# A change to a kernel

A Trainium2 kernel in raw Bass. Each change is traced through the code before it is run; then its result is given, and at the end why.

## The inputs

From the reference program:

~~~python
kernel_name = 'mk_seq_postln_d2_jaxref_r8_37ae21'
~~~

The reference program's inputs, by name, type and shape:

~~~text
L0_attn_x: float32 [4, 1024, 128]
L0_attn_t: float32 [512, 128]
L0_ffn_w_shared_in: float32 [128, 256]
L0_ffn_w_shared_out: float32 [128, 128]
L0_ffn_w1_shared: float32 [128, 256]
L0_ffn_w2: float32 [8, 128, 128]
L0_ffn_w_gate: float32 [128, 8]
L0_ffn_gate_bias: float32 [8]
L1_attn_phazor: float32 [128, 2]
L1_attn_phazor_init: float32 [128, 2]
L1_attn_last_conv_re: float32 [128]
L1_attn_last_conv_im: float32 [128]
L1_ffn_w_shared_in: float32 [128, 256]
L1_ffn_w_shared_out: float32 [128, 128]
L1_ffn_w1_shared: float32 [128, 256]
L1_ffn_w2: float32 [8, 128, 128]
L1_ffn_w_gate: float32 [128, 8]
L1_ffn_gate_bias: float32 [8]
~~~

## The kernel

This version passes the check below. Parts that the changes do not touch are left out, as marked.

~~~python
import numpy as np
import concourse.bass as bass
from concourse import mybir
from contextlib import ExitStack
F32 = mybir.dt.float32
BF16 = mybir.dt.bfloat16
ALU = mybir.AluOpType
ACT = mybir.ActivationFunctionType
AX = mybir.AxisListType
ADD, SUB, MUL = ALU.add, ALU.subtract, ALU.mult
P = 128
BATCH, TIME = 4, 1024
TAPS = 512
CHUNKS = TIME // P
WIDE = BATCH * P
HALF = WIDE // 2
GROUP = 512
TILES = GROUP // P
EXPERTS = 8
# ... lines 20 to 24 left out
HEADS = EXPERTS // 2
UNITS = 2 + 4 * TILES
SCALAR_PAIRS = (0, 1, 2, 3)
# ... lines 28 to 30 left out
def vector_pair(pair):
    return 2 + 2 * HEADS * sum(1 if p in SCALAR_PAIRS else 2 for p in range(pair))
def vector_ops(pair, half, tile):
    return vector_pair(pair) + 2 * HEADS * (half + 1) - 2 + tile + 1
def scalar_ops(pair, tile):
    return 2 * HEADS * SCALAR_PAIRS.index(pair) + HEADS * (tile + 1)
VECTOR_OPS = vector_pair(TILES)
SCALAR_OPS = 2 * HEADS * len(SCALAR_PAIRS)
# ... lines 39 to 67 left out
def constants():
# ... lines 69 to 71 left out
    return {
# ... lines 73 to 76 left out
        "rank": np.tile(np.arange(EXPERTS, 0, -1, dtype=np.float32), (P, 2 * TILES, 1)),
    }
def build(nc, d, out):
    ctx = ExitStack()
    with ctx:
        def sb(name, shape, dt=F32):
            return ctx.enter_context(nc.sbuf_tensor(name, shape, dt))
        def sem(name):
            return ctx.enter_context(nc.semaphore(name))
        xy = sb("xy", [P, CHUNKS, WIDE])
        y_all = xy[:].rearrange("p n (b c) -> p n b c", b=BATCH)
# ... lines 88 to 106 left out
        rank = sb("rank", [P, 2 * TILES, EXPERTS])
# ... lines 108 to 113 left out
        tok1 = sb("tok1", [P, 2, TILES, P])
        x1T = sb("x1T", [P, 2, GROUP])
        tok2 = sb("tok2", [P, 2, TILES, P])
        tok4 = late[0].rearrange("p (g t c) -> p g t c", g=2, t=TILES)
        x2T = sb("x2T", [P, 2, GROUP])
        y = [sb(f"y{l}", [P, 2, TILES, P]) for l in range(2)]
        part = sb("part", [P, 2, HEADS, 2, P])
# ... lines 121 to 125 left out
        NT = 2 * TILES
# ... lines 127 to 130 left out
        NB = [[sb(f"bn{i}_{g}", [P, TILES, 6]) for g in range(2)] for i in range(2)]
        SM = [[sb(f"sm{i}_{g}", [P, TILES, 2]) for g in range(2)] for i in range(2)]
        VE, NM, RS, SH, DM, QM, VR = ([[sb(f"{n}{i}_{g}", [P, TILES]) for g in range(2)] for i in range(2)]
                                      for n in ("ve", "nm", "rs", "shift", "dm", "qm", "vr"))
        stats1, sums1 = sb("stats1", [P, BATCH * NT, 6]), sb("sums1", [P, BATCH * NT, 2])
        nm1, dm1, qm1, vr1, ve1, rs1, sh1 = (sb(n, [P, BATCH, NT])
# ... lines 137 to 140 left out
        phazor, phazor_init, last = sb("phazor", [P, 2]), sb("phazor_init", [P, 2]), sb("last", [P, 2])
# ... lines 142 to 148 left out
        t_ps = [ps[6], ps[7]]
        to_tok, to_ch, route_ps = ps[0], ps[1], ps[0]
        o_ps = [ps[2], ps[3], ps[4], ps[5]]
        def hidden_ps(unit, odd):
            if unit % 2 == 0:
                return ps[6], ps[7]
            first = (2 * odd + 2 * (unit == 1)) % 4
            return o_ps[first], o_ps[first + 1]
        x_loaded = [[sem(f"x_loaded{h}_{n}") for n in range(CHUNKS)] for h in range(2)]
        t_loaded, param_loaded = sem("t_loaded"), sem("param_loaded")
        fwd_loaded = [sem(f"fwd_loaded{i}") for i in range(3)]
        inv_loaded, const_loaded = sem("inv_loaded"), sem("const_loaded")
        weights_loaded = [sem(f"weights_loaded{l}") for l in range(2)]
        set_up = sem("set_up")
        dve_t, fwd_step = sem("dve_t"), [sem(f"fwd_step{h}") for h in range(2)]
        fwd_scaled = sem("fwd_scaled")
        t_block, x_block, t_kept = sem("t_block"), sem("x_block"), sem("t_kept")
        dve_t0 = sem("dve_t0")
        products, spectra, z_block, z_kept = sem("products"), sem("spectra"), sem("z_block"), sem("z_kept")
        dve_inv, pool_inv = sem("dve_inv"), sem("pool_inv")
        pool_col, pool_tab, dve_tab = sem("pool_col"), sem("pool_tab"), sem("dve_tab")
# ... lines 170 to 175 stand in the diff
        gate_done, up_done, silu_done, h_done = (sem(n) for n in ("gate_done", "up_done", "silu_done", "h_done"))
        o_ready, combined, weighed, part_added, y_done = (
            sem(n) for n in ("o_ready", "combined", "weighed", "part_added", "y_done"))
        driven, scanned, turned, added = sem("driven"), sem("scanned"), sem("turned"), sem("added")
        summed = sem("summed")
        tok4_free = [sem(f"tok4_free{g}") for g in range(2)]
        x_dram = d["L0_attn_x"].rearrange("b (n p) c -> p n b c", p=P)
        out_dram = out.rearrange("b (g n p) c -> p b g n c", p=P, g=2)
        T_DVE = ["delta", "re3", "V3", "A", "re1", "re5", "C", "V1", "V5", "Em", "Ep", "Fm", "Fp", "re2", "re4",
                 "k0", "k6"]
        FWD = ["d06", "E", "d24", "D", "s15", "d15", "A", "B", "H", "F", "re1", "re5", "C", "G", "V1", "V5",
               "re3", "V3", "Em", "Ep", "Fm", "Fp", "V2", "V4", "re2", "re4", "k0", "k6"]
        INV_DVE = ["a", "rm", "cc", "sm", "t2", "r", "g", "v", "u", "gv", "m", "s", "um", "o", "q", "t1", "y3",
                   "f", "w", "y2", "y4", "qr", "qm", "y1", "y5", "y7"]
        INV_POOL = ["aR", "p", "e", "ep", "y0", "y6"]
        U_READY = {1: "V1", 5: "V5", 3: "V3", 2: "re2", 4: "re4", 0: "k6"}
        def after(steps, name):
            return steps.index(name) + 1
        GATE_STEPS = 19
        LN_STEPS, LN1_STEPS = TILES + 5, NT + 5
        def s_next(i):
# ... lines 197 to 199 left out
        def ch_use(i):
            if isinstance(i, int) and i == 0:
                return {1: (2, 3), 2: (4, 5), 3: (6, 7)}
            if isinstance(i, int) and i == BATCH - 1:
# ... lines 204 to 206 left out
        def norm_number(norm, b, g):
            return {2: (0, b * 4 + g), 3: (0, b * 4 + 2 + g), 4: (1, b * 2 + g + AHEAD)}[norm]
        def early(n):
            return isinstance(n, int) and n < 2
        def double_tables(engine, queue, done, steps, j):
            n, tmp = 1 << j, table_tmp
            r, i_ = powers[:, j, 0:1], powers[:, j, 1:2]
            def tick(ins):
                steps.append(0)
                ins.then_inc(done, 1)
            if steps:
                queue.wait_ge(done, len(steps))
# ... lines 219 to 222 left out
            queue.wait_ge(done, len(steps))
            tick(engine.tensor_tensor(cosT[:, n:2 * n], cosT[:, n:2 * n], tmp[:, 0:n], SUB))
            tick(engine.tensor_tensor(sinT[:, n:2 * n], sinT[:, n:2 * n], tmp[:, 512:512 + n], ADD))
        def forward_transform(engine, queue, half, part):
            tt, scaled = engine.tensor_tensor, []
            def stt(out, a, factor, b, op0, op1):
                if half == 0:
                    return engine.scalar_tensor_tensor(out, a, factor, b, op0, op1)
                k = {0: 0, 1: 1, 2: 4, 3: 6}[part] + len(scaled)
# ... lines 232 to 242 left out
            if part == 0:
# ... lines 244 to 254 left out
            if part == 1:
# ... lines 256 to 266 left out
            if part == 2:
# ... lines 268 to 275 left out
            if part == 3:
# ... lines 277 to 289 left out
        def _(sp):
            sp.dma_start(t_in, d["L0_attn_t"].rearrange("(n p) c -> p n c", p=P)).then_inc(t_loaded, 16)
            for half in range(2):
                b = 2 * half
                for n in (0, 6, 2, 4, 1, 5, 3, 7):
                    sp.dma_start(y_all[:, n, b:b + 2], x_dram[:, n, b:b + 2]).then_inc(x_loaded[half][n], 16)
                if half == 0:
                    sp.dma_start(fwd[:, 2:4], d["fwd"][:, 2:4]).then_inc(fwd_loaded[1], 16)
                    sp.dma_start(fwd[:, 0:5:4], d["fwd"][:, 0:5:4]).then_inc(fwd_loaded[2], 16)
                    sp.dma_start(inv[:], d["inv"]).then_inc(inv_loaded, 16)
                l, w = half, f"L{half}_ffn_"
                sp.dma_start(w_sin[l][:], d[w + "w_shared_in"]).then_inc(weights_loaded[l], 16)
                sp.dma_start(w_rin[l][:], d[w + "w1_shared"]).then_inc(weights_loaded[l], 16)
                sp.dma_start(w_sout[l][:], d[w + "w_shared_out"]).then_inc(weights_loaded[l], 16)
                sp.dma_start(w_exp[l][:], d[w + "w2"].rearrange("e h c -> h e c")).then_inc(weights_loaded[l], 16)
                sp.dma_start(w_gate[l][:], d[w + "w_gate"]).then_inc(weights_loaded[l], 16)
                sp.dma_start(bias[l][:], d[w + "gate_bias"].partition_broadcast(P)).then_inc(weights_loaded[l], 16)
            for g in range(2):
                sp.sem_inc(tok4_free[g], 16)
            sp.sem_inc(dve_ln[1], AHEAD * LN_STEPS)
            sp.sem_inc(pool_ln[1], AHEAD * 3)
            sp.sem_inc(normed[1], AHEAD)
# ... lines 312 to 317 stand in the diff
            store(BATCH - 1)
            for g in range(2):
                sp.wait_ge(tok4_free[g], 16 * (BATCH + 1))
        @block.tensor
        def _(pe):
            mm = nc.tensor.matmul
            def filter_block(i):
                k = ORDER[i]
                if i >= 2:
                    pe.wait_ge(t_kept, i - 1)
                for o in range(2):
                    for q in range(2):
                        last = mm(t_ps[i % 2][:, o * P:(o + 1) * P], fwd[:, k, 2 * o + q, :], t_u[:, k, q, :],
                                  start=(q == 0), stop=(q == 1))
                last.then_inc(t_block, 1)
            def forward_block(half, i):
                k = ORDER[i]
                pe.wait_ge(fwd_step[half], after(FWD, U_READY[k]))
                if half == 1 and i == 0:
                    pe.wait_ge(combined, VECTOR_OPS)
                    pe.wait_ge(weighed, SCALAR_OPS)
                if i >= 3:
                    pe.wait_ge(products, 24 * half + 4 * (i - 2))
                for o in range(2):
                    for q in range(2):
                        last = mm(x_ps[i % 3][o], fwd[:, k, 2 * o + q, :], u[k][q], start=(q == 0), stop=(q == 1))
                last.then_inc(x_block, 1)
            def inverse_block(half, i):
# ... lines 346 to 353 left out
                for o in range(2):
                    for q in range(2):
                        last = mm(x_ps[i % 3][o], inv[:, k, 2 * o + q, :], spec[k][q], start=(q == 0), stop=(q == 1))
                last.then_inc(z_block, 1)
            def channels(norm, b, g):
                if norm == 1:
                    use = g if isinstance(b, int) and b == 0 else ch_use(b - 1)[1][g]
                else:
                    use = ch_use(b)[norm][g]
                if norm == 1:
                    pe.wait_ge(normed1, b * 2 + g + 1)
                else:
                    stage, n = norm_number(norm, b, g)
                    pe.wait_ge(normed[stage], n + 1)
                if not (isinstance(use, int) and use == 0):
                    pe.wait_ge(ch_copied, use)
                for t in range(TILES):
                    last = nc.tensor.transpose(to_ch[:, t * P:(t + 1) * P], (tok1, tok2, tok3)[norm - 1][:, g, t, :],
                                               ident[:])
                last.then_inc(ch_ready, 1)
            def to_tokens(zT, g, ready, count, read, value):
                pe.wait_ge(ready, count)
                pe.wait_ge(read, value)
                for t in range(TILES):
                    last = nc.tensor.transpose(to_tok[:, t * P:(t + 1) * P], zT[:, g, t * P:(t + 1) * P], ident[:])
                last.then_inc(tok_ready, 1)
            def logits(s, l, xT, use, read=None, value=None):
# ... lines 381 to 383 left out
                for t in range(2 * TILES):
                    last = mm(route_ps[:, t * EXPERTS:(t + 1) * EXPERTS],
                              xT[:, t // TILES, (t % TILES) * P:(t % TILES + 1) * P], w_gate[l][:],
                              start=True, stop=True)
                last.then_inc(logits_done, 1)
            def unit_read(n, u):
                pair, half, tile = (u - 2) // 4, (u - 2) // 2 % 2, u % 2
                if u < 2:
                    pe.wait_ge(combined, n * VECTOR_OPS + u + 1)
                elif half == 1 and pair in SCALAR_PAIRS:
                    pe.wait_ge(weighed, n * SCALAR_OPS + scalar_ops(pair, tile))
                else:
                    pe.wait_ge(combined, n * VECTOR_OPS + vector_ops(pair, half, tile))
            def hidden(s, l, xT, unit, use, last=None, odd=False):
# ... lines 398 to 401 left out
                if unit == 2 or unit == 0 and not (isinstance(s, int) and s == 0):
                    pe.wait_ge(h_done, s * 4 + unit - 1)
                elif kind == 1 and isinstance(last, str) and last == "spectra":
# ... lines 405 to 407 left out
                elif kind == 1 and isinstance(last, str):
                    pe.wait_ge(h_done, s * 4 + unit - 3)
                elif kind == 1 and last is not None:
                    unit_read(last, UNITS - 5 + unit)
                    unit_read(last, UNITS - 4 + unit)
                elif kind == 1:
                    pe.wait_ge(z_kept, 12 if isinstance(s, int) and s == 0 else 24)
                mm(gate_ps[:], w[:, 0:P], xT[:, g, :], start=True, stop=True).then_inc(gate_done, 1)
                mm(up_ps[:], w[:, P:2 * P], xT[:, g, :], start=True, stop=True).then_inc(up_done, 1)
            def experts(s, l, odd, hooks, after=None):
# ... lines 418 to 427 left out
                for g in range(2):
                    o = bank(unit)
                    for t in range(TILES):
                        last = mm(o[:, t * P:(t + 1) * P], h_shared[l][:, g, t * P:(t + 1) * P], w_sout[l][:],
                                  start=True, stop=True)
                    last.then_inc(o_ready, 1)
                    unit += 1
                for pair in range(TILES):
                    if pair in hooks:
                        hooks[pair]()
                    for half in range(2):
                        w = w_exp[l][:, half * HEADS:(half + 1) * HEADS, :].rearrange("p e c -> p (e c)")
                        for tile in range(2):
                            g, t = pair // 2, 2 * (pair % 2) + tile
# ... lines 442 to 444 left out
            def tokens3(i, g, s):
                if g == 0:
                    to_tokens(zT, 0, added, i * 2 + 1, dve_gate, s * GATE_STEPS + 1)
                else:
                    to_tokens(zT, 1, added, i * 2 + 2, normed[0], norm_number(3, i, 0)[1] + 1)
            def experts0(i):
                experts(s_next(i), 0, True, {0: lambda: channels(3, i, 0), 2: lambda: channels(3, i, 1)})
                logits(s_next(i) + 1, 1, x3T, ch_use(i)[3][1] + 1, normed[0], norm_number(3, i, 1)[1] + 1)
            def start():
# ... lines 454 to 458 left out
                for unit in range(4):
                    hidden(1, 0, x1T, unit, ch_use(0)[1][1] + 1, last="spectra")
# ... lines 461 to 468 left out
            def body(i, more=True):
                ch = ch_use(i)
                for unit in range(4):
                    hidden(s_mid(i), 1, x3T, unit, i * 6 + 2, last=s_mid(i) - 1, odd=True)
                    if unit == 1:
                        channels(2, i, 0)
                if more:
                    channels(1, i + 1, 0)
                    for unit in range(4):
                        hidden(s_next(i), 0, x1T, unit, ch[1][unit // 2] + 1, last="hidden", odd=True)
# ... lines 479 to 510 left out
            with pe.Fori(1, BATCH - 1) as i:
                body(i)
            body(BATCH - 1, more=False)
            final, use = 2 * BATCH - 1, ch_use(BATCH - 1)[3][0]
            for unit in range(4):
                if unit == 2:
                    channels(3, BATCH - 1, 1)
                    logits(final, 1, x3T, use + 2, normed[0], norm_number(3, BATCH - 1, 1)[1] + 1)
                hidden(final, 1, x3T, unit, use + 1 + unit // 2, last=final - 1)
            experts(final, 1, True, {}, after=final)
        @block.scalar
        def _(act):
            act.dma_start(phazor[:], d["L1_attn_phazor"]).then_inc(param_loaded, 16)
            act.dma_start(phazor_init[:], d["L1_attn_phazor_init"]).then_inc(param_loaded, 16)
            act.dma_start(last[:, 0:1], d["L1_attn_last_conv_re"].rearrange("(p o) -> p o", o=1)).then_inc(param_loaded, 16)
            act.dma_start(last[:, 1:2], d["L1_attn_last_conv_im"].rearrange("(p o) -> p o", o=1)).then_inc(param_loaded, 16)
            act.dma_start(fwd[:, 1:6:4], d["fwd"][:, 1:6:4]).then_inc(fwd_loaded[0], 16)
            act.dma_start(bin0[:], d["bin0"]).then_inc(const_loaded, 16)
            act.dma_start(ident[:], d["ident"]).then_inc(const_loaded, 16)
            act.dma_start(rank[:], d["rank"]).then_inc(const_loaded, 16)
            for i, k in enumerate(ORDER[:-1]):
                act.wait_ge(t_block, i + 1)
                nc.scalar.activation(t_spec[:, k], t_ps[i % 2][:, 0:2 * P].rearrange("p (a c) -> p a c", a=2),
                                     ACT.Copy).then_inc(t_kept, 1)
            def keep_inverse(half, i):
                act.wait_ge(z_block, 6 * half + i + 1)
                for o in range(2):
                    nc.scalar.activation(z[ORDER[i]][o], x_ps[i % 3][o], ACT.Copy).then_inc(z_kept, 1)
            def normalise1(b, g):
                act.wait_ge(pool_ln1, (b + 1) * 3)
                for t in range(TILES):
                    chunk = g * TILES + t
# ... lines 543 to 554 stand in the diff
                last.then_inc(normed[stage], 1)
            def copy_channels(xT, g, use):
                act.wait_ge(ch_ready, use + 1)
                nc.scalar.activation(xT[:, g, :], to_ch[:], ACT.Copy).then_inc(ch_copied, 1)
            def silu(s, unit, odd=False, first=False):
                act.wait_ge(gate_done, s * 4 + unit + 1)
                if not (first and unit < 2):
                    act.wait_ge(h_done, s * 4 + unit - 1)
                nc.scalar.activation(sil[:, unit % 2, :], hidden_ps(unit, odd)[0][:], ACT.Silu).then_inc(silu_done, 1)
            def exponentials(s):
                act.wait_ge(dve_gate, s * GATE_STEPS + 3)
                nc.scalar.activation(expo[:], logit[:], ACT.Exp).then_inc(exp_done, 1)
            def weigh(s, l, odd, pair, first=False):
                turn = SCALAR_PAIRS.index(pair)
                act.wait_ge(dve_gate, (s + 1) * GATE_STEPS)
                if not (first and turn < 2):
                    act.wait_ge(y_done, s * len(SCALAR_PAIRS) + turn - 1)
                for tile in range(2):
                    act.wait_ge(o_ready, s * UNITS + 2 + 4 * pair + 2 + tile + 1)
                    for e in range(HEADS, EXPERTS):
                        nc.scalar.activation(part[:, (turn + odd * len(SCALAR_PAIRS)) % 2, e - HEADS, tile, :],
                                             expert_out(odd, 1, tile, e), ACT.Copy,
                                             scale=gate_w[l][:, 2 * pair + tile, e:e + 1]).then_inc(weighed, 1)
            def experts0(i, mid=True):
# ... lines 579 to 581 left out
                if not mid:
                    normalise(3, i, 1)
                weigh(s, 0, True, 1)
                if mid:
                    normalise(4, i - 1, 0)
                weigh(s, 0, True, 2)
                copy_channels(x3T, 1, ch[3][1])
                if mid:
                    normalise(4, i - 1, 1)
                weigh(s, 0, True, 3)
                normalise(2, i + 1, 0)
            def start():
# ... lines 594 to 602 left out
                normalise(2, 0, 0)
                copy_channels(x2T, 0, ch[2][0])
                normalise(2, 0, 1)
# ... lines 606 to 611 left out
                normalise(3, 0, 0)
                experts0(0, mid=False)
            def body(i, more=True):
# ... lines 615 to 628 left out
                normalise(2, i, 1)
# ... lines 630 to 637 left out
                normalise(3, i, 0)
# ... lines 639 to 643 left out
                normalise(3, i, 1)
# ... lines 645 to 647 left out
                keep_inverse(0, n)
            normalise1(0, 0)
            normalise1(0, 1)
            copy_channels(x1T, 0, 0)
            copy_channels(x1T, 1, 1)
            exponentials(0)
            silu(0, 0, odd=True, first=True)
            silu(0, 1, odd=True, first=True)
            silu(0, 2, odd=True)
            silu(0, 3, odd=True)
            start()
            with act.Fori(1, BATCH - 1) as i:
                body(i)
            body(BATCH - 1, more=False)
            final, use = 2 * BATCH - 1, ch_use(BATCH - 1)[3][0]
            silu(final, 0)
            silu(final, 1)
            copy_channels(x3T, 1, use + 1)
            exponentials(final)
            silu(final, 2)
            silu(final, 3)
            for g in range(2):
# ... lines 670 to 677 stand in the diff
            nc.gpsimd.memset(half_neg[:], -0.5).then_inc(set_up, 1)
            nc.gpsimd.memset(eps[:], EPS).then_inc(set_up, 1)
            nc.gpsimd.memset(half_pos[:], 0.5).then_inc(set_up, 1)
            nc.gpsimd.memset(euler[:], float(np.e)).then_inc(set_up, 1)
            pool.wait_ge(param_loaded, 16 * 4)
            pool.wait_ge(set_up, 4)
            def step(ins, n):
                ins.then_inc(pool_col, 1)
                pool.wait_ge(pool_col, n)
            step(tt(col[:, 0:2], phazor[:], phazor[:], MUL), 1)
            step(tt(col[:, 2:3], col[:, 0:1], col[:, 1:2], ADD), 2)
            step(tt(col[:, 3:4], col[:, 2:3], half_pos[:, 0:1], ALU.pow), 3)
            step(tt(col[:, 4:5], col[:, 2:3], half_neg[:, 0:1], ALU.pow), 4)
            step(ts_(powers[:, 0, 0:2], phazor[:], col[:, 4:5], None, MUL), 5)
            step(ts_(col[:, 5:6], col[:, 3:4], -1.0, None, MUL), 6)
            step(tt(col[:, 6:7], euler[:, 0:1], col[:, 5:6], ALU.pow), 7)
            def tick(ins):
                tab.append(0)
                ins.then_inc(pool_tab, 1)
            tab = []
            zr, zi = powers[:, :, 0], powers[:, :, 1]
            tick(nc.gpsimd.memset(cosT[:, 0:1], 1.0))
            tick(nc.gpsimd.memset(sinT[:, 0:1], 0.0))
            for j in range(9):
# ... lines 702 to 705 left out
                tick(ts_(powers[:, j + 1, 1:2], r, i_, 2.0, MUL, MUL))
# ... lines 707 to 711 left out
            tick(tt(col[:, 8:9], last[:, 1:2], i_, MUL))
            tick(tt(col[:, 9:10], last[:, 1:2], r, MUL))
            tick(tt(col[:, 12:13], last[:, 0:1], r, MUL))
            tick(tt(col[:, 13:14], last[:, 0:1], i_, MUL))
# ... lines 716 to 724 left out
            def inverse_share(half):
# ... lines 726 to 728 left out
                done, kept = half * len(INV_POOL), 12 * half
# ... lines 730 to 736 left out
                pool.wait_ge(pool_inv, done + after(INV_POOL, "e"))
                tt(ep, e, p, ADD).then_inc(pool_inv, 1)
                pool.wait_ge(pool_inv, done + after(INV_POOL, "ep"))
# ... lines 740 to 748 left out
            def scale_shift(norm, b, g):
                stage, n = norm_number(norm, b, g)
                if not early(n):
                    pool.wait_ge(normed[stage], n - 1)
                pool.wait_ge(dve_ln[stage], (n + 1) * LN_STEPS)
                tt(VE[stage][g][:], VR[stage][g][:], eps[:, 0:TILES], ADD).then_inc(pool_ln[stage], 1)
                pool.wait_ge(pool_ln[stage], n * 3 + 1)
                tt(RS[stage][g][:], VE[stage][g][:], half_neg[:, 0:TILES], ALU.pow).then_inc(pool_ln[stage], 1)
                pool.wait_ge(pool_ln[stage], n * 3 + 2)
                tt(SH[stage][g][:], NM[stage][g][:], RS[stage][g][:], MUL).then_inc(pool_ln[stage], 1)
            def add_parts(s, l, odd, pair):
                turn = SCALAR_PAIRS.index(pair)
                p, done = part[:, (turn + odd * len(SCALAR_PAIRS)) % 2], (s * len(SCALAR_PAIRS) + turn) * 2
                pool.wait_ge(weighed, s * SCALAR_OPS + scalar_ops(pair, 1))
                tt(p[:, 0:2], p[:, 0:2], p[:, 2:4], ADD).then_inc(part_added, 1)
                pool.wait_ge(part_added, done + 1)
                tt(p[:, 0], p[:, 0], p[:, 1], ADD).then_inc(part_added, 1)
                pool.wait_ge(part_added, done + 2)
                pool.wait_ge(combined, s * VECTOR_OPS + vector_ops(pair, 0, 1))
                out_ = y[l][:, pair // 2, 2 * (pair % 2):2 * (pair % 2) + 2, :]
                tt(out_, out_, p[:, 0], ADD).then_inc(y_done, 1)
# ... lines 770 to 783 left out
            def experts0(i, mid=True):
                add_parts(s_next(i), 0, True, 0)
                if mid:
                    scale_shift(4, i - 1, 0)
                else:
                    scale_shift(3, i, 1)
                add_parts(s_next(i), 0, True, 1)
                if mid:
                    scale_shift(4, i - 1, 1)
# ... lines 793 to 795 left out
                scale_shift(2, i + 1, 0)
# ... lines 797 to 799 left out
            def start():
# ... lines 801 to 803 left out
                scale_shift(2, 0, 0)
                add_parts(0, 0, False, 3)
                for n in range(BLOCKS):
                    product_sums(1, n)
                    if n == 1:
                        scale_shift(2, 0, 1)
# ... lines 810 to 814 left out
                scale_shift(3, 0, 0)
                inverse_share(1)
                experts0(0, mid=False)
            def body(i, more=True):
                ch = ch_use(i)
                drive_state(i, 0, ch[2][0] + 1)
                scale_shift(2, i, 1)
# ... lines 822 to 825 left out
                turn_state(i, 1)
                scale_shift(3, i, 0)
                if more:
                    add_parts(s_mid(i), 1, False, 0)
                add_parts(s_mid(i), 1, False, 1)
                add_parts(s_mid(i), 1, False, 2)
                scale_shift(3, i, 1)
                add_parts(s_mid(i), 1, False, 3)
                if more:
                    experts0(i)
                else:
                    scale_shift(4, i - 1, 0)
                    scale_shift(4, i - 1, 1)
            for n in range(BLOCKS):
                product_sums(0, n)
            inverse_share(0)
            scale_shift1(0)
            scale_shift1(1)
            for quarter in range(4):
                forward_transform(nc.gpsimd, pool, 1, quarter)
            start()
            with pool.Fori(1, BATCH - 1) as i:
# ... lines 848 to 858 stand in the diff
            t = [t_in[:, n, :] for n in range(4)]
            A, C, Em, Ep = (t_w[:, i, :] for i in range(4))
            U = [[t_u[:, k, i, :] for i in range(2)] for k in range(BLOCKS)]
            dve.wait_ge(t_loaded, 16)
            ts_(t[0][0:1, :], t[0][0:1, :], 1.0, None, ADD).then_inc(dve_t, 1)
            dve.wait_ge(dve_t, after(T_DVE, "delta"))
            tt(U[3][0], t[0], t[2], SUB).then_inc(dve_t, 1)
            tt(U[3][1], t[1], t[3], SUB).then_inc(dve_t, 1)
            stt(A, t[2], 0.5, t[0], MUL, ADD).then_inc(dve_t, 1)
            dve.wait_ge(dve_t, after(T_DVE, "A"))
            stt(U[1][0], t[1], ROOT, A, MUL, ADD).then_inc(dve_t, 1)
            stt(U[5][0], t[1], -ROOT, A, MUL, ADD).then_inc(dve_t, 1)
            stt(C, t[1], 0.5, t[3], MUL, ADD).then_inc(dve_t, 1)
            dve.wait_ge(dve_t, after(T_DVE, "C"))
            stt(U[1][1], t[2], ROOT, C, MUL, ADD).then_inc(dve_t, 1)
            stt(U[5][1], t[2], -ROOT, C, MUL, ADD).then_inc(dve_t, 1)
            tt(Em, t[0], t[3], SUB).then_inc(dve_t, 1)
            tt(Ep, t[0], t[3], ADD).then_inc(dve_t, 1)
            tt(U[4][1], t[1], t[2], SUB).then_inc(dve_t, 1)
            tt(U[2][1], t[1], t[2], ADD).then_inc(dve_t, 1)
            dve.wait_ge(dve_t, after(T_DVE, "Fp"))
            stt(U[2][0], U[4][1], 0.5, Em, MUL, ADD).then_inc(dve_t, 1)
# ... lines 881 to 883 left out
            def keep_filter0():
# ... lines 885 to 889 left out
                ts_(t_spec[:, 0, 1, :], ti, bin0[:, 1:2], None, MUL).then_inc(dve_t0, 1)
                ts_(t_spec0[:, 1, :], ti, bin0[:, 0:1], None, MUL).then_inc(dve_t0, 1)
# ... lines 892 to 961 left out
            def moments1(b):
# ... lines 963 to 966 left out
                done = b * LN1_STEPS + NT
                dve.wait_ge(dve_ln1, done)
                tt(sums, even, odd, ADD).then_inc(dve_ln1, 1)
                tt(dm1[:, b], even[:, :, 0], odd[:, :, 0], SUB).then_inc(dve_ln1, 1)
                dve.wait_ge(dve_ln1, done + 1)
                ts_(nm1[:, b], sums[:, :, 0], -0.5, None, MUL).then_inc(dve_ln1, 1)
                dve.wait_ge(dve_ln1, done + 2)
                stt(qm1[:, b], dm1[:, b], 0.25, dm1[:, b], MUL, MUL).then_inc(dve_ln1, 1)
                dve.wait_ge(dve_ln1, done + 4)
                stt(vr1[:, b], sums[:, :, 1], 1.0 / P, qm1[:, b], MUL, ADD).then_inc(dve_ln1, 1)
            def moments(norm, b, g, s=None):
                stage, n = norm_number(norm, b, g)
                if norm == 3:
                    dve.wait_ge(tok_ready, b * 2 + g + 1)
                else:
                    dve.wait_ge(y_done, s * len(SCALAR_PAIRS) + sum(p // 2 <= g for p in SCALAR_PAIRS))
                    if g == 1:
                        dve.wait_ge(combined, (s + 1) * VECTOR_OPS)
                for t_ in range(TILES):
                    if norm == 3:
                        source = to_tok[:, t_ * P:(t_ + 1) * P]
                    else:
                        source = y[norm // 2 - 1][:, g, t_, :]
                    nc.vector.bn_stats(NB[stage][g][:, t_, :], source).then_inc(dve_ln[stage], 1)
                done = n * LN_STEPS
                even, odd = NB[stage][g][:, :, 1:3], NB[stage][g][:, :, 4:6]
                dve.wait_ge(dve_ln[stage], done + 4)
                tt(SM[stage][g][:], even, odd, ADD).then_inc(dve_ln[stage], 1)
                tt(DM[stage][g][:], even[:, :, 0], odd[:, :, 0], SUB).then_inc(dve_ln[stage], 1)
                if not early(n):
                    dve.wait_ge(pool_ln[stage], (n - 1) * 3)
                dve.wait_ge(dve_ln[stage], done + 5)
                ts_(NM[stage][g][:], SM[stage][g][:, :, 0], -0.5, None, MUL).then_inc(dve_ln[stage], 1)
                dve.wait_ge(dve_ln[stage], done + 6)
                stt(QM[stage][g][:], DM[stage][g][:], 0.25, DM[stage][g][:], MUL, MUL).then_inc(dve_ln[stage], 1)
                dve.wait_ge(dve_ln[stage], done + 8)
                stt(VR[stage][g][:], SM[stage][g][:, :, 1], 1.0 / P, QM[stage][g][:], MUL,
                    ADD).then_inc(dve_ln[stage], 1)
# ... lines 1005 to 1023 left out
            def route_pick(s, i, values):
                done = s * GATE_STEPS + 7 + 6 * i
                dve.wait_ge(dve_gate, done)
                tt(key[:], values[:], spread(peak2[:]), ALU.is_equal).then_inc(dve_gate, 1)
                dve.wait_ge(dve_gate, done + 1)
                tt(key[:], key[:], rank[:], MUL).then_inc(dve_gate, 1)
                dve.wait_ge(dve_gate, done + 2)
                nc.vector.tensor_reduce(top[:], key[:], AX.X, ALU.max).then_inc(dve_gate, 1)
                dve.wait_ge(dve_gate, done + 3)
# ... lines 1033 to 1043 left out
            def route(s, l, part):
                if part == 0:
                    route_softmax(s)
                elif part == 1:
                    route_pick(s, 0, prob)
                elif part == 2:
                    route_rest(s)
                elif part == 3:
                    route_pick(s, 1, rest)
                elif part == 4:
# ... lines 1054 to 1058 left out
                dst = (h_shared, h_routed)[kind][l]
                tt(dst[:, g, :], hidden_ps(unit, odd)[1][:], sil[:, kind, :], MUL).then_inc(h_done, 1)
            def start_sum(s, l, odd, g, x, norm=None):
                dve.wait_ge(o_ready, s * UNITS + g + 1)
                if norm is not None:
                    dve.wait_ge(normed[norm[0]], norm[1] + 1)
                tt(y[l][:, g], o_ps[(g + 2 * odd) % 4][:].rearrange("p (t c) -> p t c", t=TILES), x[:, g],
                   ADD).then_inc(combined, 1)
            def combine(s, l, odd, pair):
                if pair == 0:
                    dve.wait_ge(dve_gate, (s + 1) * GATE_STEPS)
                done = vector_pair(pair)
                for half in range(1 if pair in SCALAR_PAIRS else 2):
                    for e in range(half * HEADS, (half + 1) * HEADS):
                        for tile in range(2):
                            if e % HEADS == 0:
                                dve.wait_ge(o_ready, s * UNITS + 2 + 4 * pair + 2 * half + tile + 1)
                            if e == 0:
                                dve.wait_ge(combined, s * VECTOR_OPS + 2)
                            else:
                                dve.wait_ge(combined, s * VECTOR_OPS + done - 1)
                            sum_ = y[l][:, pair // 2, 2 * (pair % 2) + tile, :]
# ... lines 1081 to 1086 stand in the diff
                    dve.wait_ge(driven, i * 4 + 2 * g + part + 1)
                    start = col[:, 10 + part:11 + part] if g == 0 else state[part][:, lo - 1:lo]
                    nc.vector.tensor_tensor_scan(state[part][:, lo:hi], col[:, 6:7].to_broadcast([P, GROUP]),
                                                 drive[part][:, lo:hi], start, MUL, ADD).then_inc(scanned, 1)
            def add_state(i, g):
                lo, hi = g * GROUP, (g + 1) * GROUP
                dve.wait_ge(turned, i * 4 + 2 * g + 2)
                tt(drive[0][:, lo:hi], drive[0][:, lo:hi], drive[1][:, lo:hi], SUB).then_inc(summed, 1)
                dve.wait_ge(summed, i * 2 + g + 1)
                tt(zT[:, g, :], drive[0][:, lo:hi], x2T[:, g, :], ADD).then_inc(added, 1)
            table_steps = []
            def table_tick(ins):
                table_steps.append(0)
                ins.then_inc(dve_tab, 1)
            def large_tables():
                dve.wait_ge(pool_tab, TAB_STEPS)
                for j in range(SMALL_TABLES, 10):
                    double_tables(nc.vector, dve, dve_tab, table_steps, j)
            def input_factors():
                tmp = table_tmp
                pr, pi = phazor_init[:, 0:1], phazor_init[:, 1:2]
                dve.wait_ge(dve_tab, len(table_steps))
                table_tick(ts_(in_re[:], cosT[:], pr, None, MUL))
                table_tick(ts_(in_im[:], cosT[:], pi, None, MUL))
                table_tick(ts_(tmp, sinT[:], pr, None, MUL))
                dve.wait_ge(dve_tab, len(table_steps) - 2)
                table_tick(stt(in_re[:], sinT[:], pi, in_re[:], MUL, ADD))
                dve.wait_ge(dve_tab, len(table_steps) - 1)
                table_tick(tt(in_im[:], in_im[:], tmp, SUB))
                assert len(table_steps) == DVE_TAB_STEPS, len(table_steps)
            def experts0(i, mid=True):
                s = s_next(i)
                for g in range(2):
                    start_sum(s, 0, True, g, tok1, norm_number(2, i, g))
                combine(s, 0, True, 0)
                if not mid:
                    moments(3, i, 1)
                if mid:
                    moments(4, i - 1, 0, s_mid(i))
                    moments(4, i - 1, 1, s_mid(i))
                combine(s, 0, True, 1)
                if not mid:
                    moments1(2)
                combine(s, 0, True, 2)
                if not mid:
                    moments1(3)
                moments(2, i + 1, 0, s)
                combine(s, 0, True, 3)
                route_shift(s + 1, 1)
            def start():
                for g in range(2):
                    start_sum(0, 0, False, g, tok1)
                combine(0, 0, False, 0)
                combine(0, 0, False, 1)
                combine(0, 0, False, 2)
                moments(2, 0, 0, 0)
                combine(0, 0, False, 3)
                input_factors()
                for n in range(BLOCKS):
                    multiply_spectra(1, n)
                    if n == 1:
                        moments(2, 0, 1, 0)
                for unit in range(4):
                    hidden(1, 0, unit)
                    if unit == 1:
                        scan_state(0, 0)
                route_shift(1, 0)
                scan_state(0, 1)
                add_state(0, 0)
                route(1, 0, 0)
                add_state(0, 1)
                for part in range(1, 5):
                    route(1, 0, part)
                moments(3, 0, 0)
                inverse_transform(1)
                dve.wait_ge(pool_inv, 2 * len(INV_POOL))
                dve.wait_ge(dve_inv, 2 * len(INV_DVE))
                experts0(0, mid=False)
            def body(i, more=True):
                hidden(s_mid(i), 1, 0, odd=True)
                hidden(s_mid(i), 1, 1, odd=True)
                moments(2, i, 1, s_mid(i) - 1)
                hidden(s_mid(i), 1, 2, odd=True)
# ... lines 1170 to 1186 left out
                for g in range(2):
                    start_sum(s_mid(i), 1, False, g, tok3, norm_number(4, i - 2, g))
                if more:
                    moments(3, i, 0)
                combine(s_mid(i), 1, False, 0)
                if more:
                    add_state(i, 1)
                    route(s_next(i), 0, 0)
                else:
                    add_state(i, 0)
                    scan_state(i, 1)
                combine(s_mid(i), 1, False, 1)
                if more:
                    route(s_next(i), 0, 1)
                    route(s_next(i), 0, 2)
                else:
                    moments(3, i, 0)
                    add_state(i, 1)
                combine(s_mid(i), 1, False, 2)
                moments(3, i, 1)
                combine(s_mid(i), 1, False, 3)
                if more:
                    route(s_next(i), 0, 3)
                    route(s_next(i), 0, 4)
                    experts0(i)
# ... lines 1212 to 1219 stand in the diff
                multiply_spectra(0, n)
            inverse_transform(0)
            dve.wait_ge(pool_inv, len(INV_POOL))
            dve.wait_ge(dve_inv, len(INV_DVE))
            moments1(0)
            moments1(1)
            large_tables()
            dve.wait_ge(weights_loaded[0], 16 * 6)
            route_shift(0, 0)
            for unit in range(4):
                route(0, 0, unit)
                hidden(0, 0, unit, odd=True)
            route(0, 0, 4)
            dve.wait_ge(weights_loaded[1], 16 * 6)
            start()
            with dve.Fori(1, BATCH - 1) as i:
                body(i)
            body(BATCH - 1, more=False)
            final = 2 * BATCH - 1
            hidden(final, 1, 0)
            hidden(final, 1, 1)
            route_shift(final, 1)
            route(final, 1, 0)
            route(final, 1, 1)
            hidden(final, 1, 2)
            route(final, 1, 2)
            hidden(final, 1, 3)
            route(final, 1, 3)
            route(final, 1, 4)
            for g in range(2):
                start_sum(final, 1, True, g, tok3, norm_number(4, BATCH - 2, g))
            for pair in range(4):
# ... lines 1252 to 1258 stand in the diff
          "L1_ffn_w_gate", "L1_ffn_gate_bias"]
def kernel(**inputs):
    import concourse.bacc as bacc
    from concourse.bass_utils import run_bass_kernel_spmd
    nc = bacc.Bacc("TRN2", target_bir_lowering=False, num_devices=1)
    arrays, aps = {}, {}
    for name, value in [(n, inputs[n]) for n in INPUTS] + list(constants().items()):
        a = np.ascontiguousarray(value)
        arrays[f"in_{name}"] = a
        aps[name] = nc.dram_tensor(f"in_{name}", a.shape, mybir.dt.from_np(a.dtype), kind="ExternalInput").ap()
    out = nc.dram_tensor("out_0", (BATCH, TIME, P), F32, kind="ExternalOutput").ap()
    build(nc, aps, out)
    r = run_bass_kernel_spmd(nc, [arrays], core_ids=[0])
    return r.results[0]["out_0"]
~~~

## The check

Each version is built for the chip and then run in the instruction-level simulator with its race detector on. The run must end, and the outputs must be finite and agree with the reference within bounds. A version can fail by a data race, a semaphore race, a deadlock, NaN or inf, wrong values, a read of memory that it has not written, or a refusal by the build. The simulator fills memory that was never written with NaN and refuses most reads of bytes that still belong to an earlier tile.

## Change 1, to the kernel above

~~~diff
--- before.py
+++ after.py
@@ -170,6 +170,7 @@
         dve_ln = [sem(f"dve_ln_set{i}") for i in range(2)]
         pool_ln = [sem(f"pool_ln_set{i}") for i in range(2)]
         normed = [sem(f"normed_set{i}") for i in range(2)]
+        normed_last = sem("normed_last")
         dve_ln1, pool_ln1, normed1 = sem("dve_ln1"), sem("pool_ln1"), sem("normed1")
         tok_ready, ch_ready, ch_copied = sem("tok_ready"), sem("ch_ready"), sem("ch_copied")
         logits_done, dve_gate, exp_done = (sem(n) for n in ("logits_done", "dve_gate", "exp_done"))
@@ -312,6 +313,8 @@
             def store(b):
                 for g in range(2):
                     sp.wait_ge(normed[1], norm_number(4, b, g)[1] + 1)
+                    if isinstance(b, int) and g == 1:
+                        sp.wait_ge(normed_last, 1)
                     sp.dma_start(out_dram[:, b, g], tok4[:, g]).then_inc(tok4_free[g], 16)
             with sp.Fori(1, BATCH) as i:
                 store(i - 1)
@@ -543,12 +546,12 @@
                     last = nc.scalar.activation(tok1[:, g, t, :], y_all[:, chunk, b, :], ACT.Identity,
                                                 bias=sh1[:, b, chunk:chunk + 1], scale=rs1[:, b, chunk:chunk + 1])
                 last.then_inc(normed1, 1)
-            def normalise(norm, b, g):
+            def normalise(norm, b, g, tiles=TILES):
                 stage, n = norm_number(norm, b, g)
                 if norm == 4:
                     act.wait_ge(tok4_free[g], (b + 1) * 16)
                 act.wait_ge(pool_ln[stage], (n + 1) * 3)
-                for t in range(TILES):
+                for t in range(tiles):
                     source = {2: y[0][:, g, t, :], 3: to_tok[:, t * P:(t + 1) * P], 4: y[1][:, g, t, :]}[norm]
                     last = nc.scalar.activation((tok2, tok3, tok4)[norm - 2][:, g, t, :], source, ACT.Identity,
                                                 bias=SH[stage][g][:, t:t + 1], scale=RS[stage][g][:, t:t + 1])
@@ -670,8 +673,8 @@
                 normalise(4, BATCH - 2, g)
             for pair in SCALAR_PAIRS:
                 weigh(final, 1, True, pair)
-            for g in range(2):
-                normalise(4, BATCH - 1, g)
+            normalise(4, BATCH - 1, 0)
+            normalise(4, BATCH - 1, 1, tiles=2)
         @block.gpsimd
         def _(pool):
             tt, ts_ = nc.gpsimd.tensor_tensor, nc.gpsimd.tensor_scalar
@@ -848,11 +851,10 @@
                 body(i)
             body(BATCH - 1, more=False)
             final = 2 * BATCH - 1
-            for pair in range(4):
-                if pair == 3:
-                    scale_shift(4, BATCH - 1, 0)
+            for pair in range(3):
                 add_parts(final, 1, True, pair)
-            scale_shift(4, BATCH - 1, 1)
+            for g in range(2):
+                scale_shift(4, BATCH - 1, g)
         @block.vector
         def _(dve):
             tt, ts_, stt = nc.vector.tensor_tensor, nc.vector.tensor_scalar, nc.vector.scalar_tensor_tensor
@@ -1081,6 +1083,26 @@
                             stt(sum_, expert_out(odd, half, tile, e), gate_w[l][:, 2 * pair + tile, e:e + 1], sum_,
                                 MUL, ADD).then_inc(combined, 1)
                             done += 1
+            def add_last_parts(s):
+                p, done = part[:, (SCALAR_PAIRS.index(3) + len(SCALAR_PAIRS)) % 2], (s + 1) * 2 * len(SCALAR_PAIRS) - 2
+                for tile in range(2):
+                    dve.wait_ge(weighed, s * SCALAR_OPS + scalar_ops(3, tile))
+                    tt(p[:, 0:2, tile], p[:, 0:2, tile], p[:, 2:4, tile], ADD).then_inc(part_added, 1)
+                    dve.wait_ge(part_added, done + 3 * tile + 1)
+                    tt(p[:, 0, tile], p[:, 0, tile], p[:, 1, tile], ADD).then_inc(part_added, 1)
+                    dve.wait_ge(part_added, done + 3 * tile + 2)
+                    dve.wait_ge(combined, s * VECTOR_OPS + vector_ops(3, 0, tile))
+                    out_ = y[1][:, 1, 2 + tile, :]
+                    tt(out_, out_, p[:, 0, tile], ADD).then_inc((part_added, y_done)[tile], 1)
+                dve.wait_ge(part_added, done + 3)
+            def normalise_last(b):
+                stage, n = norm_number(4, b, 1)
+                dve.wait_ge(tok4_free[1], (b + 1) * 16)
+                dve.wait_ge(pool_ln[stage], (n + 1) * 3)
+                for t_ in range(2, TILES):
+                    last = ts_(tok4[:, 1, t_, :], y[1][:, 1, t_, :], RS[stage][1][:, t_:t_ + 1],
+                               SH[stage][1][:, t_:t_ + 1], MUL, ADD)
+                last.then_inc(normed_last, 1)
             def scan_state(i, g):
                 lo, hi = g * GROUP, (g + 1) * GROUP
                 for part in range(2):
@@ -1212,8 +1234,8 @@
                 else:
                     moments(4, i - 1, 0, s_mid(i))
                     moments(4, i - 1, 1, s_mid(i))
-            for part in range(4):
-                forward_transform(nc.vector, dve, 0, part)
+            for quarter in range(4):
+                forward_transform(nc.vector, dve, 0, quarter)
             for n in range(BLOCKS):
                 if n == BLOCKS - 1:
                     keep_filter0()
@@ -1252,7 +1274,9 @@
                 combine(final, 1, True, pair)
                 if pair == 2:
                     moments(4, BATCH - 1, 0, final)
+            add_last_parts(final)
             moments(4, BATCH - 1, 1, final)
+            normalise_last(BATCH - 1)
 INPUTS = ["L0_attn_x", "L0_attn_t", "L0_ffn_w_shared_in", "L0_ffn_w_shared_out", "L0_ffn_w1_shared", "L0_ffn_w2",
           "L0_ffn_w_gate", "L0_ffn_gate_bias", "L1_attn_phazor", "L1_attn_phazor_init", "L1_attn_last_conv_re",
           "L1_attn_last_conv_im", "L1_ffn_w_shared_in", "L1_ffn_w_shared_out", "L1_ffn_w1_shared", "L1_ffn_w2",
~~~

### Trace

1. The hunks, in order.
 - A new semaphore `normed_last`.
 - SP `store`: an added wait on `normed_last` when `b` is a Python int and `g == 1`.
 - ACT `normalise` gains `tiles`; the final call for `(4, BATCH - 1, 1)` runs only tiles 0 and 1.
 - Pool: the final loop drops `add_parts` for pair 3 and then runs both `scale_shift` calls.
 - DVE gains `add_last_parts` (part slot, y[1], `weighed`, `part_added`, `combined`, `y_done`) and `normalise_last` (tok4, y[1], RS, SH, `tok4_free`, `pool_ln`, `normed_last`).
 - DVE: loop variable `part` becomes `quarter`; the tail calls the two new functions around `moments(4, 3, 1, final)`.

2. Names. Does `part` inside `add_last_parts` mean the buffer? A `for part in range(4)` at the level of `_(dve)` would have made it a local integer there. The rename to `quarter` removes that binding; the other printed uses of `part` as an integer are parameters or loop variables inside nested functions. The buffer from `build` is reached.

3. Store. In the SP loop `store(i - 1)` has a loop register as `b`, so no added wait. `store(BATCH - 1)` has b = 3, an int, so g = 1 waits for `normed[1]` and `normed_last >= 1`. ACT supplies tiles 0 and 1, DVE tiles 2 and 3. All four tiles precede the DMA.

4. `normalise_last(3)`. It waits `tok4_free[1] >= 64`: 16 from SP's start plus 16 each from stores 0, 1, 2, so the earlier contents have been read out. It waits `pool_ln[1] >= (n + 1) * 3`, the last count of `scale_shift(4, 3, 1)`, so RS and SH are written. The operands are SBUF fp32 tensors and two [P,1] fp32 scalars, of one dtype, as the Trainium skill's vector scalar-operand page demands. The formula is y * RS + SH, the same as ACT's scale and bias. The increment sits on the second of two DVE instructions; the engine is strict FIFO by the skill. This closes.

5. Shapes in `add_last_parts`. `part` is [P, 2, 4, 2, P], with slot (3 + 4) % 2 = 1. `p` is [P, 4, 2, P]. `p[:, 0:2, tile]` and `p[:, 2:4, tile]` are [P, 2, P]; `p[:, 0, tile]` and the y slice are [P, P]. ACT's pair 3 weighs into `(turn + odd * 4) % 2` = 1, the same slot. Sum over four experts: heads 0+2 and 1+3, then the two together. Values are right.

6. Does DVE read part before ACT writes it? `scalar_ops(3, 0)` = 24 + 4 = 28 and `scalar_ops(3, 1)` = 32. ACT's counts for pair 3 go 25..32 with tile 0 first. At 28 tile 0 is whole, at 32 tile 1. Slot reuse against Pool's pair 1 is held by ACT's `y_done >= s * 4 + 2`. No data race on part.

7. y[1] accumulation. With s = 7, the DVE expert updates of pair 3 end at `vector_ops(3, 0, tile)` = vector_pair(3) + 7 + tile, with vector_pair(3) = 2 + 24 = 26, so 33 and 34; VECTOR_OPS is 34. Both are waited on before the adds. Pool's pair 2 writes tiles 0 and 1 of group 1, DVE's adds tiles 2 and 3: disjoint. `moments(4, 3, 1, 7)` wants `y_done >= 28 + 4` = 32: Pool gives 29, 30, 31 in all, DVE one more. All four are needed. The tile 0 result is also covered by the last `part_added` wait.

8. Counts of `part_added`. For s = 7 Pool has made 56 increments before the final stage, then 2 per pair for pairs 0, 1, 2, ending at 62. DVE's `done` = 8 * 8 - 2 = 62. Tile 0 waits for 63, 64 and adds a third; tile 1 waits for 66 and 67, where 62 + 3 + 1 = 66. Final wait 65. All totals can be reached, so there is no deadlock. Since a DVE wait for 63 needs all 62 Pool increments and DVE's first, DVE's own waits are unambiguous.

9. The other side: can DVE's increments meet Pool's waits? Pool's pair 2 has turn 2 and done = (28 + 2) * 2 = 60. It increments, then runs `pool.wait_ge(part_added, done + 1)` = 61, increments, then waits for 62. DVE's first increment would stand in for one of these if it can come before Pool has passed them.

10. What precedes that first DVE increment? Its direct wait is `weighed` at pair 3, tile 0. ACT's `weigh` for turn 3 waits `y_done >= 28 + 3 - 1` = 30, which is Pool's pair 1, not pair 2. On DVE before it, `moments(4, 3, 0, 7)` waits `y_done >= 28 + 2` = 30, again only pairs 0 and 1. `combine(final, 1, True, 3)` waits `o_ready` and `combined`, supplied by PE and DVE. The printed `unit_read` on PE waits `combined` and `weighed`, never a Pool semaphore. ACT's `normalise(4, BATCH - 2, g)` stands before the weighs and concerns earlier Pool work. Pool's pair 2 add depends on `weighed` 24 only and nothing passes its progress on.

11. A possible schedule: Pool sits with 60 at the first add of pair 2, which has been issued but is not complete. ACT finishes pair 3 tile 0, DVE finishes its combine and its first add, and `part_added` becomes 61. Pool's wait for 61 passes while its own `p[:, 0:2]` add has not landed. The Trainium skill says consecutive Pool instructions need the completion semaphore when another core's partitions are read; here each core reads its own partitions, so the visible damage may be none. But the wait can be met by either engine's increment, and the same holds for 62. Before the change only Pool raised `part_added`.

12. Does the same ambiguity hit `y_done`? DVE's increment comes after its wait for 67, hence after all of Pool's part adds, and after ACT's last `y_done` wait (30, before pair 3 is weighed). The only later wait needs all four. That semaphore closes; `part_added` does not.

13. Weighing. Values, shapes, names, tok4 ownership and final counts hold, so wrong values and a hang are unlikely. What remains is that Pool's waits at 61 and 62 are unordered with DVE's first increment of `part_added`, on every schedule in the ordering sense even if timing usually favours Pool. The forecast is a semaphore race, with the residual doubt being whether the detector judges ordering or only observed values.

Verdict before the run: it fails with a semaphore race (chance of passing: 20 in 100).

### Result

The version failed with a semaphore race.

~~~text
SemaphoreRace: DVE (I-4456) increments semaphore 166:part_added from 62 to 63 and is not ordered after Pool (I-2622)'s wait for it >= 61, which can be met by Pool (I-2620) (incremented it to 61) and also by this update: on hardware the wait may pass after either.
~~~

## Trying a fix

Step 11 found it: DVE's I-4456 raises `part_added` (62 to 63 in this run) unordered after Pool's I-2622 wait for 61, which I-2620 should meet. A semaphore raised only by DVE removes every such increment from Pool's waits, including 62, without waiting for pair 2.

~~~diff
--- before.py
+++ after.py
@@ -171,5 +171,5 @@
         pool_ln = [sem(f"pool_ln_set{i}") for i in range(2)]
         normed = [sem(f"normed_set{i}") for i in range(2)]
-        normed_last = sem("normed_last")
+        normed_last, last_added = sem("normed_last"), sem("last_added")
         dve_ln1, pool_ln1, normed1 = sem("dve_ln1"), sem("pool_ln1"), sem("normed1")
         tok_ready, ch_ready, ch_copied = sem("tok_ready"), sem("ch_ready"), sem("ch_copied")
@@ -1085,15 +1085,15 @@
                             done += 1
             def add_last_parts(s):
-                p, done = part[:, (SCALAR_PAIRS.index(3) + len(SCALAR_PAIRS)) % 2], (s + 1) * 2 * len(SCALAR_PAIRS) - 2
+                p = part[:, (SCALAR_PAIRS.index(3) + len(SCALAR_PAIRS)) % 2]
                 for tile in range(2):
                     dve.wait_ge(weighed, s * SCALAR_OPS + scalar_ops(3, tile))
-                    tt(p[:, 0:2, tile], p[:, 0:2, tile], p[:, 2:4, tile], ADD).then_inc(part_added, 1)
-                    dve.wait_ge(part_added, done + 3 * tile + 1)
-                    tt(p[:, 0, tile], p[:, 0, tile], p[:, 1, tile], ADD).then_inc(part_added, 1)
-                    dve.wait_ge(part_added, done + 3 * tile + 2)
+                    tt(p[:, 0:2, tile], p[:, 0:2, tile], p[:, 2:4, tile], ADD).then_inc(last_added, 1)
+                    dve.wait_ge(last_added, 3 * tile + 1)
+                    tt(p[:, 0, tile], p[:, 0, tile], p[:, 1, tile], ADD).then_inc(last_added, 1)
+                    dve.wait_ge(last_added, 3 * tile + 2)
                     dve.wait_ge(combined, s * VECTOR_OPS + vector_ops(3, 0, tile))
                     out_ = y[1][:, 1, 2 + tile, :]
-                    tt(out_, out_, p[:, 0, tile], ADD).then_inc((part_added, y_done)[tile], 1)
-                dve.wait_ge(part_added, done + 3)
+                    tt(out_, out_, p[:, 0, tile], ADD).then_inc((last_added, y_done)[tile], 1)
+                dve.wait_ge(last_added, 3)
             def normalise_last(b):
                 stage, n = norm_number(4, b, 1)
~~~

`part_added` is again raised by Pool alone and ends at 62. `last_added` starts at 0 and its waits are 1, 2, 4, 5 and 3, all reachable. DVE may now raise `y_done` before Pool's pair 2 does, but the waits for 30 on ACT and DVE come earlier, and the last wait needs all 32. One more semaphore must fit. Some doubt remains over faults the first hid in `normalise_last` and the store. Chance of passing: 88 in 100.

The patched version passed the check.

The run confirms that separating the counts clears the report, though the patched version was not run on a chip. The patch cures the fault and keeps the whole change, for one more semaphore; DVE's waits also no longer hold it until Pool's part adds of pair 2 are done. The forecast's "DVE may now raise `y_done` before Pool's pair 2 does" was already possible: 67 did not cover Pool's third y add. Holding DVE's first increment until `y_done` reaches 31 would also order it, but would lose overlap.

## Why change 1 failed

The rule that decides comes from the checker's ordering test. An increment that a wait did not count is safe if it is ordered after that wait, or after the increments which the wait counted. DVE's first increment in `add_last_parts` was ordered after neither. Before the change Pool alone raised `part_added`, so its program order and its own waits gave that order.

On a chip, DVE's own waits stay sound, since 63 needs all 62 Pool increments. The weakened waits guard Pool adds whose operands all start at partition 0, so each Q7 core reads what it wrote. The Trainium skill's GPSIMD page describes the stale read for a different core only, so damage is unclear. Not run.

The trace in hindsight. The forecast was right. Step 10 decided it: pair 3 is gated by `y_done` 30, while Pool's pair 2 yields 31. Recounted, these hold: 56 + 6 = 62 Pool increments, `tok4_free` 64, `vector_ops` 33 and 34. The doubt left in step 13, whether the checker judges ordering or only what occurred, is settled: it objected although DVE's increment came after Pool's in that run. The patched version keeps the change's split of the work and passes, so no second fault showed behind this one.

To carry over. When work that raises a counting semaphore moves partly to a second engine, check that the new engine's first increment is ordered after every lower-count wait on that semaphore, on whichever engine, or after the increments which that wait counts, even if the new engine's own waits count correctly.
